# A change to a kernel

A Trainium2 kernel in Tile for eight cores. Each change is traced through the code before it is run; then its result is given, and at the end why.

## The inputs

From the reference program:

~~~python
kernel_name = 'mk_recurrent_d1_jaxref_r8_b316b1'
~~~

The reference program's inputs, by name, type and shape, before any split over the cores:

~~~text
L0_attn_u: bfloat16 [4, 256, 256]
L0_attn_W_in: bfloat16 [1156, 256]
L0_attn_W_conv: bfloat16 [640, 1, 4]
L0_attn_b_conv: bfloat16 [640]
L0_attn_dt_bias: bfloat16 [4]
L0_attn_A_log: bfloat16 [4]
L0_attn_D: bfloat16 [4]
L0_attn_norm_w: bfloat16 [512]
L0_attn_W_out: bfloat16 [256, 512]
L0_ffn_wg: bfloat16 [256, 8]
L0_ffn_fc1_w: bfloat16 [8, 256, 1024]
L0_ffn_fc1_b: bfloat16 [8, 1024]
L0_ffn_fc2_w: bfloat16 [8, 1024, 256]
L0_ffn_fc2_b: bfloat16 [8, 256]
~~~

## The kernel

This version passes the check below. Parts that the changes do not touch are left out, as marked.

~~~python
import numpy as np
import ml_dtypes
import concourse.bass as bass
import concourse.tile as tile
from concourse import mybir
from concourse.libnrt import PhysicalAddress, get_dma_mask_from_physical, logical_to_physical_core_id
BF = mybir.dt.bfloat16
F32 = mybir.dt.float32
ACT = mybir.ActivationFunctionType
ALU = mybir.AluOpType
AX = mybir.AxisListType
ET = mybir.EngineType
GROUPS = [list(range(8))]
def input_shard_spec():
    e8 = ("core_a", "core_b", "hbm")
    return {
        "L0_ffn_fc1_w": (e8, None, None),
        "L0_ffn_fc1_b": (e8, None),
        "L0_ffn_fc2_w": (e8, None, None),
        "L0_ffn_fc2_b": (e8, None),
        "L0_attn_dt_bias": ("hbm",),
        "L0_attn_A_log": ("hbm",),
# ... lines 23 to 25 left out
    }
def route(arm, r):
    chip = arm.logical - arm.logical % 8
    here = logical_to_physical_core_id(arm.logical, arm.node_id_4, trn_type="TRN2")
    there = logical_to_physical_core_id(chip + r, arm.node_id_4, trn_type="TRN2")
    pa = PhysicalAddress.from_phys(there, node_id=arm.node_id_4)
    return dict(pid=pa.pnc, routing_id=pa.rid, dma_engine_mask=get_dma_mask_from_physical(here, there))
def lanes(arm, src, dst):
    chip = arm.logical - arm.logical % 8
    a, b = (logical_to_physical_core_id(chip + r, arm.node_id_4, trn_type="TRN2") for r in (src, dst))
    return get_dma_mask_from_physical(a, b).bit_count()
def kernel(tc, ins, outs):
    nc = tc.nc
    u = ins["L0_attn_u"][:].flatten_outer_dims()
    w_in, w_conv, b_conv = ins["L0_attn_W_in"], ins["L0_attn_W_conv"], ins["L0_attn_b_conv"]
    out = outs[0]
    pt_d = nc.inline_tensor(np.eye(8, dtype=np.float32), name="ptab")
    V, S, G, T = nc.vector, nc.scalar, nc.gpsimd, nc.tensor
    with tc.sbuf_pool(name="sb", bufs=1) as sb, tc.psum_pool(name="ps", bufs=1) as ps:
        def pst(tag, name, shape=(128, 512), dtype=F32):
            return ps.tile(list(shape), dtype, name=name, tag=tag, bufs={"t": 2, "l": 1, "g": 2, "m": 3}[tag])
        def sbt(name, shape, dtype=BF):
            return sb.tile(list(shape), dtype, name=name)
        x = sbt("x", [128, 8, 256])
        ptab = sbt("ptabt", [128, 8], F32)
        xo = sbt("xo", [128, 256])
        wg = sbt("wg", [128, 2, 8])
        winx = sbt("winx", [128, 3, 256])
        winz = sbt("winz", [128, 2, 256])
        wdt = sbt("wdt", [2, 256])
# ... lines 56 to 63 left out
        b1 = sbt("b1", [128, 8])
        b2 = sbt("b2", [128, 256])
        bcv = sbt("bcv", [1, 640])
        ident = sbt("ident", [128, 128])
# ... lines 68 to 82 left out
        bcx = sbt("bcx", [128, 384])
        xr = u.rearrange("(n p) d -> p n d", p=128)
        sy = nc.sync.dma_start
        ysend = [sbt(f"ysend{q}", [128, 8, 128]) for q in range(2)]
        yrecv = [sbt(f"yrecv{q}", [128, 8, 128]) for q in range(2)]
        ssend = sbt("ssend", [128, 260])
        srecv = sbt("srecv", [128, 260])
        full = sbt("full", [128, 8, 256])
        def bc128(ap):
            return ap[:].unsqueeze(0).to_broadcast([128, 2])
        G.memset(b2[:], 0.0)
        with tc.manual_schedule(engines={ET.SP}):
            sy(out=wg[:], in_=ins["L0_ffn_wg"][:, :].rearrange("(k p) e -> p k e", p=128))
            for q in (0, 2):
                sy(out=x[:, 2 * q:2 * q + 2, :], in_=xr[:, 2 * q:2 * q + 2, :])
            sy(out=winx[:, 2, :], in_=w_in[1024:1152, :])
            sy(out=wcv[:], in_=w_conv[:, 0, :].rearrange("(t p) k -> p t k", p=128))
            pid = nc.sync.partition_id()
            par = pid % 2
            sy(out=winx[:, 0:2, :], in_=w_in[bass.ds(par * 256 + 512, 256), :].rearrange("(t p) d -> p t d", p=128))
            sy(out=alog[:], in_=bc128(ins["L0_attn_A_log"]))
            sy(out=dtb[:], in_=bc128(ins["L0_attn_dt_bias"]))
            sy(out=fc1[:], in_=ins["L0_ffn_fc1_w"][0].rearrange("(k p) h -> p k h", p=128))
            sy(out=b1[:], in_=ins["L0_ffn_fc1_b"][0].rearrange("(p m) -> p m", m=8))
            sy(out=bcv[:], in_=b_conv[:].unsqueeze(0))
            sy(out=winz[:], in_=w_in[bass.ds(par * 256, 256), :].rearrange("(t p) d -> p t d", p=128))
            sy(out=nwr[:], in_=ins["L0_attn_norm_w"][:].rearrange("(c p) -> c p", p=128))
            sy(out=wout[:], in_=ins["L0_attn_W_out"][:, :].rearrange("(t p) c -> p t c", p=128))
            sy(out=b2[0:1, :], in_=ins["L0_ffn_fc2_b"][:, :])
            sy(out=fc2[:], in_=ins["L0_ffn_fc2_w"][0].rearrange("(p m) d -> p m d", m=8))
            sy(out=dpar[:], in_=bc128(ins["L0_attn_D"]))
            sy(out=xo[:], in_=u[bass.ds(pid * 128, 128), :])
        ENG = {ET.PE, ET.Activation, ET.DVE, ET.Pool}
        with tc.manual_schedule(engines=ENG):
            for q in (1, 3):
                S.dma_start(out=x[:, 2 * q:2 * q + 2, :], in_=xr[:, 2 * q:2 * q + 2, :])
            S.preload_act_table_set("natural_log_exp_and_others")
            apid = nc.scalar.partition_id()
            apar = apid % 2
            S.dma_start(out=ptab[:], in_=pt_d[bass.ds(apid, 1), :].to_broadcast([128, 8]))
            S.dma_start(out=wdt[:], in_=w_in[bass.ds(apar * 2 + 1152, 2), :])
            V.memset(zero[:], 0.0)
            V.memset(mean_w[:], 1.0 / 256.0)
            V.memset(ones[:], 1.0)
# ... lines 127 to 144 left out
            pp = ppid % 2
            def tri(out_, in_, step, cm, op, fill, n=128):
                G.affine_select(out=out_, in_=in_, pattern=[[step, n]], compare_op=op, fill=fill, base=0, channel_multiplier=cm)
            tri(ident[:], ones[:, 0:128], -1, 1, ALU.is_equal, 0.0)
            G.iota(iota[:], pattern=[[1, 256]], base=-256, channel_multiplier=0, allow_small_or_imprecise_dtypes=True)
            tri(ustr[:], ones[:, 0:128], 1, -1, ALU.is_gt, 0.0)
            tri(lstr[:], ones[:, 0:128], -1, 1, ALU.is_gt, 0.0)
            G.tensor_scalar(out=n256[:], in0=ident[:], scalar1=-256.0, scalar2=None, op0=ALU.mult)
            tri(uif[:], ones[:, 0:128], 1, -1, ALU.is_ge, 0.0)
            t2 = sbt("t2", [128, 2])
            G.tensor_tensor(out=t2[:], in0=ident[:, 0:2], in1=ident[:, 2:4], op=ALU.add)
            G.tensor_tensor(out=t2[:], in0=t2[:], in1=ident[:, 4:6], op=ALU.add)
            sel = sbt("sel", [128, 2, 128])
            G.tensor_copy(out=sel[:], in_=t2[:].unsqueeze(2).to_broadcast([128, 2, 128]))
            G.tensor_scalar(out=maskn[:, 0:128], in0=lstr[:], scalar1=-1e30, scalar2=None, op0=ALU.mult)
            G.tensor_scalar(out=maskn[:, 256:384], in0=lstr[:], scalar1=-1e30, scalar2=None, op0=ALU.mult)
            dz = pst("m", "dz")
            def dummy(n, w=512):
                for _ in range(n):
                    T.matmul(dz[:, 0:w], zero[:, 0:128], zero[:, 0:w], start=True, stop=True)
            dummy(2)
            st = sbt("st", [128, 8, 6], F32)
            xT = sbt("xT", [128, 2, 1024])
            lg_sb = sbt("lgs", [128, 8, 10], F32)
            def x_t(q, e):
                tp = pst("t" if q < 2 else "m", f"xtp{q}", (128, 2, 256), BF)
                for k in range(2):
                    for jj in range(2):
                        T.transpose(tp[:, k, jj * 128:(jj + 1) * 128], x[:, 2 * q + jj, k * 128:(k + 1) * 128], ident[:])
                if e is S:
                    S.copy(out=xT[:, :, q * 256:(q + 1) * 256], in_=tp[:])
                else:
                    V.tensor_copy(out=xT[:, :, q * 256:(q + 1) * 256], in_=tp[:])
            def stats(j):
                V.bn_stats(out=st[:, j, :], in_=x[:, j, :])
            wmp = pst("l", "wmp", (128, 8))
            for k in range(2):
                T.matmul(wmp[:], mean_w[:], wg[:, k, :], start=(k == 0), stop=(k == 1))
            r0 = sbt("r0", [128, 2, 8], F32)
            wgo = sbt("wgo", [128, 2, 3, 8], F32)
            V.tensor_tensor(out=r0[:], in0=wg[:], in1=wmp[:].unsqueeze(1).to_broadcast([128, 2, 8]), op=ALU.subtract)
            V.tensor_copy(out=wgs[:, :, 0, 0:8], in_=r0[:])
            V.tensor_tensor(out=r0[:], in0=r0[:], in1=wgs[:, :, 0, 0:8], op=ALU.subtract)
            V.tensor_copy(out=wgs[:, :, 1, 0:8], in_=r0[:])
            V.tensor_tensor(out=wgs[:, :, 2, 0:8], in0=r0[:], in1=wgs[:, :, 1, 0:8], op=ALU.subtract)
            x_t(0, S)
            stats(0)
            stats(1)
            x_t(1, S)
            x_t(2, V)
            V.tensor_tensor(out=wgo[:], in0=wgs[:, :, :, 0:8],
                            in1=ptab[:].unsqueeze(1).unsqueeze(1).to_broadcast([128, 2, 3, 8]), op=ALU.mult)
            x_t(3, S)
            with nc.allow_low_precision("one-hot sum is exact"):
                V.tensor_reduce(out=wgs[:, :, :, 8:9], in_=wgo[:], axis=AX.X, op=ALU.add)
            stats(2)
            stats(3)
            lg = pst("l", "lg", (128, 8, 30))
            def logits(q):
                for j in (2 * q, 2 * q + 1):
                    for k in range(2):
                        T.matmul(lg[:, j, :], xT[:, k, j * 128:(j + 1) * 128], wgs[:, k].rearrange("p t e -> p (t e)"),
                                 start=(k == 0), stop=(k == 1))
            winT = sbt("winT", [128, 2, 640])
            wdT = sbt("wdT", [128, 2, 2])
            wbp = pst("t", "wbp", (128, 2, 386), BF)
            for q in range(4):
                logits(q)
            for k in range(2):
                T.transpose(wbp[:, k, 384:386], wdt[:, k * 128:(k + 1) * 128], ident[0:2, 0:2])
                T.transpose(wbp[:, k, 256:384], winx[:, 2, k * 128:(k + 1) * 128], ident[:])
            dummy(3)
            wdm = pst("m", "wdm", (128, 2))
            ss = sbt("ss", [128, 4], F32)
            sj = sbt("sj", [128, 256])
            for j in range(4, 8):
                S.activation(out=sj[:], in_=x[:, j, :], func=ACT.Square, accum_out=ss[:, j - 4:j - 3])
            S.copy(out=wdT[:], in_=wbp[:, :, 384:386])
            wdr = sbt("wdr", [128, 2, 2], F32)
            wds = sbt("wds", [128, 2, 2, 2])
            wdmS = sbt("wdmS", [128, 2], F32)
            V.tensor_reduce(out=lg_sb[:], in_=lg[:].rearrange("p n (t e) -> p n e t", t=3), axis=AX.X, op=ALU.add)
            gt = sbt("gt", [128, 8, 8])
            V.tensor_tensor(out=gt[:], in0=lg_sb[:, :, 0:8], in1=lg_sb[:, :, 8:9].to_broadcast([128, 8, 8]), op=ALU.is_gt)
            smv = lg_sb[:, 4:8, 9:10]
            V.tensor_scalar(out=st[:, 4:8, 1:2], in0=smv, scalar1=1.0 / 256.0, scalar2=None, op0=ALU.mult)
            mu = sbt("mu", [128, 8, 1], F32)
            df = sbt("df", [128, 8, 1], F32)
# ... lines 233 to 253 left out
            G.tensor_tensor(out=wdr[:], in0=wdT[:], in1=wdmS[:].unsqueeze(1).to_broadcast([128, 2, 2]), op=ALU.subtract)
            G.tensor_copy(out=wds[:, :, 0, :], in_=wdr[:])
            G.tensor_tensor(out=wds[:, :, 1, :], in0=wdr[:], in1=wds[:, :, 0, :], op=ALU.subtract)
            V.tensor_tensor(out=df[:], in0=st[:, :, 1:2], in1=st[:, :, 4:5], op=ALU.subtract)
            V.tensor_tensor(out=m2[:, 0:4], in0=st[:, 0:4, 2:3], in1=st[:, 0:4, 5:6], op=ALU.add)
            V.tensor_tensor(out=m2[:, 4:8, 0], in0=sm2[:], in1=ss[:], op=ALU.add)
            V.scalar_tensor_tensor(out=df[:], in0=df[:], scalar=64.0, in1=df[:], op0=ALU.mult, op1=ALU.mult)
            V.tensor_tensor(out=mu[:], in0=st[:, :, 1:2], in1=st[:, :, 4:5], op=ALU.add)
            posc = sbt("posc", [128, 8], F32)
            V.tensor_reduce(out=posc[:], in_=pos[:].rearrange("p s n -> p n s"), axis=AX.X, op=ALU.min)
            V.tensor_tensor(out=m2[:], in0=m2[:], in1=df[:], op=ALU.add)
            for k in range(2):
                for t in range(2):
                    T.transpose(wbp[:, k, t * 128:(t + 1) * 128], winx[:, t, k * 128:(k + 1) * 128], ident[:])
            dt_p = pst("m", "dt_p", (128, 2, 4))
            for j in range(2):
                for k in range(2):
                    T.matmul(dt_p[:, j, :], xT[:, k, bass.ds(pb * 256 + j * 128, 128)], wds[:, k].rearrange("p t h -> p (t h)"),
                             start=(k == 0), stop=(k == 1))
            S.activation(out=lv[:], in_=m2[:, :, 0], func=ACT.Ln, scale=1.0 / 256.0, bias=epst[:])
            S.activation(out=rs[:], in_=lv[:], func=ACT.Exp, scale=-0.5)
            aug = sbt("aug", [128, 8, 6])
            S.copy(out=aug[:, :, 0], in_=rs[:])
            S.copy(out=winT[:, :, 256:640], in_=wbp[:, :, 0:384])
            wcx = sbt("wcx", [128, 3, 4])
            S.copy(out=wcx[:, 2, :], in_=wcv[:, 4, :])
            S.copy(out=wcx[:, 0:2, :], in_=wcv[:, bass.ds(apar * 2, 2), :])
            S.copy(out=bcx[0:1, 0:256], in_=bcv[:, bass.ds(apar * 256, 256)])
            S.copy(out=bcx[0:1, 256:384], in_=bcv[:, 512:640])
            aexp = sbt("aexp", [128, 2], F32)
            S.activation(out=aexp[:], in_=alog[:], func=ACT.Exp)
            P = sbt("P", [128, 8, 256])
            def onehot(e, j):
                e.tensor_scalar(out=P[:, j, :], in0=iota[:], scalar1=posc[:, j:j + 1], scalar2=None, op0=ALU.is_equal)
            dps = [pst("g", f"dp{i}", (128, 256)) for i in range(2)]
            PT = sbt("PT", [128, 2, 1024])
            ptp = [pst("t" if i == 0 else "m", f"ptp{i}", (128, 1024), BF) for i in range(2)]
            def p_t(j):
                for i in range(2):
                    T.transpose(ptp[i][:, j * 128:(j + 1) * 128], P[:, j, i * 128:(i + 1) * 128], ident[:])
            def disp(j):
                for i in range(2):
                    T.matmul(dps[i][:], P[:, j, i * 128:(i + 1) * 128], x[:, j, :], start=(j == 0), stop=(j == 7))
# ... lines 297 to 305 left out
            onehot(V, 3)
            V.tensor_tensor(out=aug[:, :, 1], in0=rs[:], in1=aug[:, :, 0], op=ALU.subtract)
            V.tensor_copy(out=aug[:, :, 2], in_=nmr[:])
            onehot(V, 4)
            V.tensor_tensor(out=aug[:, :, 3], in0=nmr[:], in1=aug[:, :, 2], op=ALU.subtract)
            onehot(V, 5)
            onehot(V, 6)
            V.tensor_reduce(out=m1[:], in_=lg_sb[:, :, 0:8], axis=AX.X, op=ALU.max)
            V.tensor_reduce(out=v22(dv0), in_=dt_p[:].rearrange("p j (t h) -> p j h t", t=2), axis=AX.X, op=ALU.add)
            V.tensor_tensor(out=qd[:], in0=lg_sb[:, :, 0:9], in1=m1[:].unsqueeze(2).to_broadcast([128, 8, 9]), op=ALU.subtract)
            V.tensor_tensor(out=v22(dv), in0=v22(dv0), in1=rs[:, bass.ds(vb * 2, 2)].unsqueeze(2).to_broadcast([128, 2, 2]), op=ALU.mult)
            V.tensor_tensor(out=qd[:], in0=qd[:], in1=rs[:].unsqueeze(2).to_broadcast([128, 8, 9]), op=ALU.mult)
            V.tensor_tensor(out=v22(dv), in0=v22(dv), in1=dtb[:].unsqueeze(1).to_broadcast([128, 2, 2]), op=ALU.add)
            V.scalar_tensor_tensor(out=da[:], in0=dv[:], scalar=-1.0, in1=dv[:], op0=ALU.mult, op1=ALU.min)
            for j in range(6):
                disp(j)
            sl_p = pst("l", "sl_p", (128, 2, 4))
            for i in range(2):
                for jj in range(8):
                    T.matmul(sl_p[:, i, :], P[:, jj, i * 128:(i + 1) * 128], aug[:, jj, 0:4], start=(jj == 0), stop=(jj == 7))
            disp(6)
            disp(7)
            sl = sbt("sl", [128, 4], F32)
            ex = sbt("ex", [128, 8, 9], F32)
            S.activation(out=de[:], in_=da[:], func=ACT.Exp)
            dn = sbt("dn", [128, 2, 256])
            V.tensor_scalar(out=du[:], in0=de[:], scalar1=1.0, scalar2=None, op0=ALU.add)
            V.tensor_reduce(out=sl[:], in_=sl_p[:].rearrange("p i (a t) -> p (i a) t", t=2), axis=AX.X, op=ALU.add)
            V.tensor_scalar(out=dn[:, 0, :], in0=dps[0][:], scalar1=sl[:, 0:1], scalar2=sl[:, 1:2], op0=ALU.mult, op1=ALU.add)
            S.activation(out=ex[:], in_=qd[:], func=ACT.Exp)
            S.activation(out=dl[:], in_=du[:], func=ACT.Ln)
            S.activation(out=dn[:, 1, :], in_=dps[1][:], func=ACT.Identity, scale=sl[:, 2:3], bias=sl[:, 3:4])
            S.preload_act_table_set("gelu_and_others")
            for j in range(5):
                p_t(j)
            dT = sbt("dT", [128, 2, 256])
            dtp = pst("t", "dtp", (128, 2, 256), BF)
            for i in range(2):
                for k in range(2):
                    T.transpose(dtp[:, k, i * 128:(i + 1) * 128], dn[:, i, k * 128:(k + 1) * 128], ident[:])
            xnm = sbt("xnm", [128, 2, 256])
            def own_norm(j):
                V.tensor_scalar(out=xnm[:, j, :], in0=x[:, bass.ds(vb * 2 + j, 1), :].rearrange("p a f -> p (a f)"),
                                scalar1=rs[:, bass.ds(vb * 2 + j, 1)], scalar2=nmr[:, bass.ds(vb * 2 + j, 1)],
                                op0=ALU.mult, op1=ALU.add)
            own_norm(0)
            V.tensor_copy(out=dT[:], in_=dtp[:])
            own_norm(1)
            b1f = sbt("b1f", [128, 8], F32)
            G.tensor_copy(out=b1f[:], in_=b1[:])
            diag = sbt("diag", [128, 12, 128])
            def mk_diag(t0, t1):
                n = (t1 - t0) * 4
                G.tensor_tensor(out=diag[:, t0 * 4:t1 * 4], in0=ident[:].unsqueeze(1).to_broadcast([128, n, 128]),
                                in1=wcx[:, t0:t1].rearrange("p t k -> p (t k)").unsqueeze(2).to_broadcast([128, n, 128]), op=ALU.mult)
            mk_diag(2, 3)
            mk_diag(0, 2)
            G.memset(full[:], 0.0)
            mtp = pst("m", "mtp", (128, 2, 2, 128), BF)
            zs = sbt("zs", [128, 2, 256])
            zt = sbt("zt", [128, 2, 256])
            wzp = pst("m", "wzp", (128, 2, 256), BF)
            xmT = sbt("xmT", [128, 2, 256])
            def mamba_t():
                for j in range(2):
                    for k in range(2):
                        T.transpose(mtp[:, k, j, :], xnm[:, j, k * 128:(k + 1) * 128], ident[:])
                for k in range(2):
                    for t in range(2):
                        T.transpose(wzp[:, k, t * 128:(t + 1) * 128], winz[:, t, k * 128:(k + 1) * 128], ident[:])
            def softplus():
                V.tensor_scalar(out=dd[:], in0=du[:], scalar1=-1.0, scalar2=1e-30, op0=ALU.add, op1=ALU.add)
                V.tensor_copy(out=PT[:, 0, :], in_=ptp[0][:])
                V.reciprocal(out=dr[:], in_=dd[:])
                V.tensor_copy(out=xmT[:], in_=mtp[:].rearrange("p k j l -> p k (j l)"))
                V.tensor_copy(out=PT[:, 1, :], in_=ptp[1][:])
                V.tensor_tensor(out=dr[:], in0=dr[:], in1=de[:], op=ALU.mult)
                V.tensor_copy(out=winT[:, :, 0:256], in_=wzp[:])
                V.scalar_tensor_tensor(out=dq[:], in0=dl[:], scalar=1e-30, in1=dr[:], op0=ALU.add, op1=ALU.mult)
                V.scalar_tensor_tensor(out=dt[:], in0=dv[:], scalar=0.0, in1=dq[:], op0=ALU.max, op1=ALU.add)
                V.scalar_tensor_tensor(out=adt[:], in0=v22(dt), scalar=-1.0,
                                       in1=aexp[:].unsqueeze(1).to_broadcast([128, 2, 2]), op0=ALU.mult, op1=ALU.mult)
            adt = sbt("adt", [128, 2, 2], F32)
            def proj(ts):
                xp = pst("m", f"xp{ts[0]}", (128, 2, 256))
                for i, t in enumerate(ts):
                    for k in range(2):
                        T.matmul(xp[:, i, :], winT[:, k, 256 + t * 128:384 + t * 128], xmT[:, k, :], start=(k == 0), stop=(k == 1))
                V.tensor_copy(out=xpre[:, ts[0]:ts[0] + len(ts), 4:260], in_=xp[:, 0:len(ts), :])
# ... lines 395 to 397 left out
            hT = sbt("hT", [128, 8, 256])
            def ffn1(mm):
                hp = pst("g", f"hp{mm}", (128, 2, 256))
                for i in range(2):
                    m = mm * 2 + i
                    for k in range(2):
                        T.matmul(hp[:, i, :], fc1[:, k, m:1024:8], dT[:, k, :], start=(k == 0), stop=(k == 1))
                for i in range(2):
                    m = mm * 2 + i
                    S.activation(out=hT[:, m, :], in_=hp[:, i, :], func=ACT.Gelu, bias=b1f[:, m:m + 1])
            ffn1(0)
            for j in range(5, 8):
                p_t(j)
            ffn1(1)
            mamba_t()
            softplus()
            ffn1(2)
            ffn1(3)
            proj((2,))
            proj((0, 1))
            ads = sbt("ads", [128, 2, 3, 2])
            ar = sbt("ar", [128, 2, 2], F32)
            G.tensor_copy(out=ads[:, :, 0, :], in_=adt[:])
            G.tensor_tensor(out=ar[:], in0=adt[:], in1=ads[:, :, 0, :], op=ALU.subtract)
            G.tensor_copy(out=ads[:, :, 1, :], in_=ar[:])
            G.tensor_tensor(out=ads[:, :, 2, :], in0=ar[:], in1=ads[:, :, 1, :], op=ALU.subtract)
            e8 = sbt("e8", [128, 8, 8], F32)
            for j in range(8):
                V.max(out=e8[:, j, :], in_=ex[:, j, 0:8])
            z8 = sbt("z8", [128, 8], F32)
            V.tensor_reduce(out=z8[:], in_=ex[:, :, 0:8], axis=AX.X, op=ALU.add)
            p1 = sbt("p1", [128, 8], F32)
            gs = sbt("gs", [128, 8], F32)
            ga = sbt("ga", [128, 8], F32)
            cown = sbt("cown", [128, 2, 2], F32)
            nwc = sbt("nwc", [128, 2], F32)
            zp = pst("m", "zp", (128, 2, 256))
            for t in range(2):
                for k in range(2):
                    T.matmul(zp[:, t, :], winT[:, k, t * 128:(t + 1) * 128], xmT[:, k, :], start=(k == 0), stop=(k == 1))
            nw_p = pst("t", "nw_p", (128, 2), BF)
            T.transpose(nw_p[:], nwr[:], ident[0:2, 0:2])
            wop = pst("t", "wop", (128, 2, 256), BF)
            for c in range(2):
                for t in range(2):
                    T.transpose(wop[:, c, t * 128:(t + 1) * 128], wout[:, t, c * 128:(c + 1) * 128], ident[:])
            cc_p = pst("l", "cc_p", (128, 2, 3, 2))
            av = lambda j: ads[:, j].rearrange("p t h -> p (t h)")
            T.matmul(cc_p[:, 0].rearrange("p t h -> p (t h)"), uif[:], av(0), start=True, stop=True)
            T.matmul(cc_p[:, 1].rearrange("p t h -> p (t h)"), uif[:], av(1), start=True, stop=False)
            T.matmul(cc_p[:, 1].rearrange("p t h -> p (t h)"), ones[:, 0:128], av(0), start=False, stop=True)
            V.reciprocal(out=p1[:], in_=z8[:])
            V.tensor_tensor(out=gs[:], in0=e8[:, :, 0], in1=e8[:, :, 1], op=ALU.add)
            V.tensor_scalar(out=nwc[:], in0=nw_p[:], scalar1=128.0 ** 0.5, scalar2=None, op0=ALU.mult)
            V.tensor_tensor(out=gs[:], in0=gs[:], in1=p1[:], op=ALU.mult)
            V.tensor_tensor(out=ga[:], in0=ex[:, :, 8], in1=p1[:], op=ALU.mult)
            V.tensor_reduce(out=cown[:], in_=cc_p[:].rearrange("p j t h -> p j h t"), axis=AX.X, op=ALU.add)
            V.tensor_scalar(out=gs[:], in0=gs[:], scalar1=1e-9, scalar2=None, op0=ALU.max)
            S.activation(out=zt[:], in_=zp[:], func=ACT.Tanh, scale=0.5)
            V.reciprocal(out=gs[:], in_=gs[:])
            V.scalar_tensor_tensor(out=zs[:], in0=zt[:], scalar=1.0, in1=zp[:], op0=ALU.add, op1=ALU.mult)
            V.tensor_tensor(out=ga[:], in0=ga[:], in1=gs[:], op=ALU.mult)
            csv = csb[:, :, 0:6].rearrange("p j (t h) -> p j t h", t=3)
            cr1 = sbt("cr1", [128, 2, 2], F32)
            bias = sbt("bias", [128, 2, 2], F32)
            G.tensor_copy(out=csv[:, :, 0, :], in_=cown[:])
            G.tensor_tensor(out=cr1[:], in0=cown[:], in1=csv[:, :, 0, :], op=ALU.subtract)
            G.tensor_copy(out=csv[:, :, 1, :], in_=cr1[:])
            G.tensor_tensor(out=csv[:, :, 2, :], in0=cr1[:], in1=csv[:, :, 1, :], op=ALU.subtract)
            G.tensor_scalar(out=bias[:], in0=cown[:], scalar1=-1.0, scalar2=None, op0=ALU.mult)
            dph = sbt("dph", [128, 2], F32)
            G.tensor_scalar(out=dph[:], in0=dpar[:], scalar1=0.5, scalar2=None, op0=ALU.mult)
            dI = sbt("dI", [128, 2, 128])
            G.tensor_tensor(out=dI[:], in0=ident[:].unsqueeze(1).to_broadcast([128, 2, 128]),
                            in1=dph[:].unsqueeze(2).to_broadcast([128, 2, 128]), op=ALU.mult)
            bcp = pst("m", "bcp", (128, 256))
            for k in range(4):
                T.matmul(bcp[:], diag[:, 8 + k, :], xpre[:, 2, 1 + k:257 + k], start=(k == 0), stop=False)
            T.matmul(bcp[:], bcx[:, 256:384], ones[:], start=False, stop=True)
            cp = pst("m", "cp", (128, 2, 256))
            for t in range(2):
                for k in range(4):
                    T.matmul(cp[:, t, :], diag[:, t * 4 + k, :], xpre[:, t, 1 + k:257 + k], start=(k == 0), stop=False)
                T.matmul(cp[:, t, :], bcx[:, t * 128:(t + 1) * 128], ones[:], start=False, stop=True)
            S.activation(out=th[:, 2, :], in_=bcp[:], func=ACT.Tanh, scale=0.5)
            V.tensor_copy(out=aug[:, :, 4], in_=ga[:])
            V.tensor_tensor(out=aug[:, :, 5], in0=ga[:], in1=aug[:, :, 4], op=ALU.subtract)
            for i in range(2):
                V.scalar_tensor_tensor(out=bc[:, i, :], in0=th[i * 64:(i + 1) * 64, 2, :], scalar=1.0, in1=bcp[i * 64:(i + 1) * 64, :],
                                       op0=ALU.add, op1=ALU.mult)
            woT = sbt("woT", [128, 2, 256])
            for c in range(2):
# ... lines 490 to 493 left out
            for i in range(2):
                for j in range(8):
                    T.matmul(gc_p[:, i, :], P[:, j, i * 128:(i + 1) * 128], aug[:, j, 4:6], start=(j == 0), stop=(j == 7))
            ct_p = pst("t", "ct_p", (128, 2, 128), BF)
            for j in range(2):
                T.transpose(ct_p[:, j, :], csb[:, j], ident[:])
# ... lines 500 to 504 left out
            eo = sbt("eo", [128, 2, 256])
            def ffn2(i):
                ep = pst("g", f"ep{i}", (128, 256))
                T.matmul(ep[:], ones[:, 0:128], b2[:], start=True, stop=False)
                for m in range(8):
                    T.matmul(ep[:], hT[:, m, i * 128:(i + 1) * 128], fc2[:, m, :], start=False, stop=(m == 7))
                if i == 0:
                    V.tensor_scalar(out=eo[:, i, :], in0=ep[:], scalar1=gc[:, i:i + 1], scalar2=None, op0=ALU.mult)
                else:
                    S.activation(out=eo[:, i, :], in_=ep[:], func=ACT.Copy, scale=gc[:, i:i + 1])
# ... lines 515 to 520 left out
            E = sbt("E", [128, 2, 384])
# ... lines 522 to 532 left out
            xtk = sbt("xtk", [128, 4, 128])
            V.tensor_tensor(out=xtk[:], in0=xkp[:], in1=dt[:].unsqueeze(2).to_broadcast([128, 4, 128]), op=ALU.mult)
            ffn2(1)
            MT = sbt("MT", [128, 2, 384])
# ... lines 537 to 539 left out
            for h in range(2):
                T.matmul(y_p[:, h, :], dI[:, h, :], xc[:, h, :], start=True, stop=False)
                T.matmul(y_p[:, h, :], xtk[:, h, :], MT[:, h, 0:256], start=False, stop=False)
                T.matmul(y_p[:, h, 128:256], xtk[:, 2 + h, :], MT[:, h, 256:384], start=False, stop=True)
            gT = sbt("gT", [128, 2, 256])
            V.tensor_tensor(out=gT[:], in0=y_p[:], in1=zs[:], op=ALU.mult)
            def scatter(q):
                ev = [(0, 4, "g", S), (4, 6, "g", S), (6, 8, "t", V)]
                for a, b, tag, e in ev:
                    yp = pst(tag, f"yp{q}{a}", (128, b - a, 128))
                    for j in range(a, b):
                        for c in range(2):
                            T.matmul(yp[:, j - a, :], PT[:, c, j * 128:(j + 1) * 128], eo[:, c, q * 128:(q + 1) * 128],
                                     start=(c == 0), stop=(c == 1))
                    if e is V:
                        V.tensor_copy(out=ysend[q][:, a:b, :], in_=yp[:])
                    else:
                        S.copy(out=ysend[q][:, a:b, :], in_=yp[:])
            gsq = sbt("gsq", [128, 2, 256])
            scatter(0)
            V.tensor_tensor(out=gsq[:], in0=gT[:], in1=gT[:], op=ALU.mult)
            so_p = pst("m", "so_p", (128, 256))
            mo_p = pst("t", "mo_p", (128, 1))
            for c in range(2):
                T.matmul(so_p[:], gT[:, c, bass.ds((1 - pp) * 128, 128)], woT[:, c, :], start=(c == 0), stop=(c == 1))
            S.copy(out=ssend[:, 0:256], in_=so_p[:])
            scatter(1)
            for c in range(2):
                T.matmul(mo_p[:], gsq[:, c, bass.ds((1 - pp) * 128, 128)], ones[:, 0:1], start=(c == 0), stop=(c == 1))
            V.memset(ssend[:, 258:260], 0.0)
            V.tensor_copy(out=ssend[:, 256:257], in_=mo_p[:])
            V.tensor_tensor(out=ssend[:, 257:258], in0=mo_p[:], in1=ssend[:, 256:257], op=ALU.subtract)
        with tc.collective(replica_groups=GROUPS, shared_outs=[yrecv[0][:], yrecv[1][:], srecv[:]], sems=4, stream="a") as cc:
            ya, yb, pair, done = cc.sems
            n = cc.remote_dma_broadcast_einops(yrecv[0][:], ysend[0][:], remote_sem=ya, rearrange="R p S f -> S p R f")
            for arm in tc.SwitchCoreId([ET.Pool]):
# ... lines 576 to 624 left out
~~~

## The check

Each version is built for the chip and then run in the instruction-level simulator with its race detector on. The run must end, and the outputs must be finite and agree with the reference within bounds. A version can fail by a data race, a semaphore race, a deadlock, NaN or inf, wrong values, a read of memory that it has not written, or a refusal by the build. The simulator fills memory that was never written with NaN and refuses most reads of bytes that still belong to an earlier tile. Tile gives a tile its slot at its first write; tiles of one tag take their slots in the order in which the code first writes them, while other ready work may be reordered; a deadlock over slots is found when the kernel is built.

## Change 1, to the kernel above

~~~diff
--- before.py
+++ after.py
@@ -92,13 +92,14 @@
             return ap[:].unsqueeze(0).to_broadcast([128, 2])
         G.memset(b2[:], 0.0)
         with tc.manual_schedule(engines={ET.SP}):
-            sy(out=wg[:], in_=ins["L0_ffn_wg"][:, :].rearrange("(k p) e -> p k e", p=128))
-            for q in (0, 2):
+            for q in range(4):
                 sy(out=x[:, 2 * q:2 * q + 2, :], in_=xr[:, 2 * q:2 * q + 2, :])
+            pid = nc.sync.partition_id()
+            sy(out=ptab[:], in_=pt_d[bass.ds(pid, 1), :].to_broadcast([128, 8]))
+            par = pid % 2
+            sy(out=wdt[:], in_=w_in[bass.ds(par * 2 + 1152, 2), :])
             sy(out=winx[:, 2, :], in_=w_in[1024:1152, :])
             sy(out=wcv[:], in_=w_conv[:, 0, :].rearrange("(t p) k -> p t k", p=128))
-            pid = nc.sync.partition_id()
-            par = pid % 2
             sy(out=winx[:, 0:2, :], in_=w_in[bass.ds(par * 256 + 512, 256), :].rearrange("(t p) d -> p t d", p=128))
             sy(out=alog[:], in_=bc128(ins["L0_attn_A_log"]))
             sy(out=dtb[:], in_=bc128(ins["L0_attn_dt_bias"]))
@@ -114,13 +115,10 @@
             sy(out=xo[:], in_=u[bass.ds(pid * 128, 128), :])
         ENG = {ET.PE, ET.Activation, ET.DVE, ET.Pool}
         with tc.manual_schedule(engines=ENG):
-            for q in (1, 3):
-                S.dma_start(out=x[:, 2 * q:2 * q + 2, :], in_=xr[:, 2 * q:2 * q + 2, :])
             S.preload_act_table_set("natural_log_exp_and_others")
+            S.dma_start(out=wg[:], in_=ins["L0_ffn_wg"][:, :].rearrange("(k p) e -> p k e", p=128))
             apid = nc.scalar.partition_id()
             apar = apid % 2
-            S.dma_start(out=ptab[:], in_=pt_d[bass.ds(apid, 1), :].to_broadcast([128, 8]))
-            S.dma_start(out=wdt[:], in_=w_in[bass.ds(apar * 2 + 1152, 2), :])
             V.memset(zero[:], 0.0)
             V.memset(mean_w[:], 1.0 / 256.0)
             V.memset(ones[:], 1.0)
@@ -158,6 +156,8 @@
             G.tensor_copy(out=sel[:], in_=t2[:].unsqueeze(2).to_broadcast([128, 2, 128]))
             G.tensor_scalar(out=maskn[:, 0:128], in0=lstr[:], scalar1=-1e30, scalar2=None, op0=ALU.mult)
             G.tensor_scalar(out=maskn[:, 256:384], in0=lstr[:], scalar1=-1e30, scalar2=None, op0=ALU.mult)
+            notme = sbt("notme", [128, 8], F32)
+            G.tensor_scalar(out=notme[:], in0=ptab[:], scalar1=-1.0, scalar2=1.0, op0=ALU.mult, op1=ALU.add)
             dz = pst("m", "dz")
             def dummy(n, w=512):
                 for _ in range(n):
@@ -177,19 +177,19 @@
                     V.tensor_copy(out=xT[:, :, q * 256:(q + 1) * 256], in_=tp[:])
             def stats(j):
                 V.bn_stats(out=st[:, j, :], in_=x[:, j, :])
+            x_t(0, S)
             wmp = pst("l", "wmp", (128, 8))
             for k in range(2):
                 T.matmul(wmp[:], mean_w[:], wg[:, k, :], start=(k == 0), stop=(k == 1))
             r0 = sbt("r0", [128, 2, 8], F32)
             wgo = sbt("wgo", [128, 2, 3, 8], F32)
+            stats(0)
+            stats(1)
             V.tensor_tensor(out=r0[:], in0=wg[:], in1=wmp[:].unsqueeze(1).to_broadcast([128, 2, 8]), op=ALU.subtract)
             V.tensor_copy(out=wgs[:, :, 0, 0:8], in_=r0[:])
             V.tensor_tensor(out=r0[:], in0=r0[:], in1=wgs[:, :, 0, 0:8], op=ALU.subtract)
             V.tensor_copy(out=wgs[:, :, 1, 0:8], in_=r0[:])
             V.tensor_tensor(out=wgs[:, :, 2, 0:8], in0=r0[:], in1=wgs[:, :, 1, 0:8], op=ALU.subtract)
-            x_t(0, S)
-            stats(0)
-            stats(1)
             x_t(1, S)
             x_t(2, V)
             V.tensor_tensor(out=wgo[:], in0=wgs[:, :, :, 0:8],
@@ -199,6 +199,7 @@
                 V.tensor_reduce(out=wgs[:, :, :, 8:9], in_=wgo[:], axis=AX.X, op=ALU.add)
             stats(2)
             stats(3)
+            dummy(1, 256)
             lg = pst("l", "lg", (128, 8, 30))
             def logits(q):
                 for j in (2 * q, 2 * q + 1):
@@ -213,7 +214,7 @@
             for k in range(2):
                 T.transpose(wbp[:, k, 384:386], wdt[:, k * 128:(k + 1) * 128], ident[0:2, 0:2])
                 T.transpose(wbp[:, k, 256:384], winx[:, 2, k * 128:(k + 1) * 128], ident[:])
-            dummy(3)
+            dummy(4)
             wdm = pst("m", "wdm", (128, 2))
             ss = sbt("ss", [128, 4], F32)
             sj = sbt("sj", [128, 256])
@@ -266,10 +267,6 @@
                 for t in range(2):
                     T.transpose(wbp[:, k, t * 128:(t + 1) * 128], winx[:, t, k * 128:(k + 1) * 128], ident[:])
             dt_p = pst("m", "dt_p", (128, 2, 4))
-            for j in range(2):
-                for k in range(2):
-                    T.matmul(dt_p[:, j, :], xT[:, k, bass.ds(pb * 256 + j * 128, 128)], wds[:, k].rearrange("p t h -> p (t h)"),
-                             start=(k == 0), stop=(k == 1))
             S.activation(out=lv[:], in_=m2[:, :, 0], func=ACT.Ln, scale=1.0 / 256.0, bias=epst[:])
             S.activation(out=rs[:], in_=lv[:], func=ACT.Exp, scale=-0.5)
             aug = sbt("aug", [128, 8, 6])
@@ -287,7 +284,6 @@
                 e.tensor_scalar(out=P[:, j, :], in0=iota[:], scalar1=posc[:, j:j + 1], scalar2=None, op0=ALU.is_equal)
             dps = [pst("g", f"dp{i}", (128, 256)) for i in range(2)]
             PT = sbt("PT", [128, 2, 1024])
-            ptp = [pst("t" if i == 0 else "m", f"ptp{i}", (128, 1024), BF) for i in range(2)]
             def p_t(j):
                 for i in range(2):
                     T.transpose(ptp[i][:, j * 128:(j + 1) * 128], P[:, j, i * 128:(i + 1) * 128], ident[:])
@@ -317,8 +313,14 @@
             V.tensor_tensor(out=qd[:], in0=qd[:], in1=rs[:].unsqueeze(2).to_broadcast([128, 8, 9]), op=ALU.mult)
             V.tensor_tensor(out=v22(dv), in0=v22(dv), in1=dtb[:].unsqueeze(1).to_broadcast([128, 2, 2]), op=ALU.add)
             V.scalar_tensor_tensor(out=da[:], in0=dv[:], scalar=-1.0, in1=dv[:], op0=ALU.mult, op1=ALU.min)
-            for j in range(6):
+            for j in range(4):
                 disp(j)
+            for j in range(2):
+                for k in range(2):
+                    T.matmul(dt_p[:, j, :], xT[:, k, bass.ds(pb * 256 + j * 128, 128)], wds[:, k].rearrange("p t h -> p (t h)"),
+                             start=(k == 0), stop=(k == 1))
+            disp(4)
+            disp(5)
             sl_p = pst("l", "sl_p", (128, 2, 4))
             for i in range(2):
                 for jj in range(8):
@@ -336,6 +338,7 @@
             S.activation(out=dl[:], in_=du[:], func=ACT.Ln)
             S.activation(out=dn[:, 1, :], in_=dps[1][:], func=ACT.Identity, scale=sl[:, 2:3], bias=sl[:, 3:4])
             S.preload_act_table_set("gelu_and_others")
+            ptp = [pst("t" if i == 0 else "l", f"ptp{i}", (128, 1024), BF) for i in range(2)]
             for j in range(5):
                 p_t(j)
             dT = sbt("dT", [128, 2, 256])
@@ -343,6 +346,21 @@
             for i in range(2):
                 for k in range(2):
                     T.transpose(dtp[:, k, i * 128:(i + 1) * 128], dn[:, i, k * 128:(k + 1) * 128], ident[:])
+            b1f = sbt("b1f", [128, 8], F32)
+            G.tensor_copy(out=b1f[:], in_=b1[:])
+            diag = sbt("diag", [128, 12, 128])
+            def mk_diag(t0, t1):
+                n = (t1 - t0) * 4
+                G.tensor_tensor(out=diag[:, t0 * 4:t1 * 4], in0=ident[:].unsqueeze(1).to_broadcast([128, n, 128]),
+                                in1=wcx[:, t0:t1].rearrange("p t k -> p (t k)").unsqueeze(2).to_broadcast([128, n, 128]), op=ALU.mult)
+            mk_diag(2, 3)
+            oth = sbt("oth", [128, 8, 8], F32)
+            om = sbt("om", [128, 8], F32)
+            z8 = sbt("z8", [128, 8], F32)
+            gs = sbt("gs", [128, 8], F32)
+            ga = sbt("ga", [128, 8], F32)
+            G.tensor_tensor(out=oth[:], in0=ex[:, :, 0:8], in1=notme[:].unsqueeze(1).to_broadcast([128, 8, 8]), op=ALU.mult)
+            mk_diag(0, 2)
             xnm = sbt("xnm", [128, 2, 256])
             def own_norm(j):
                 V.tensor_scalar(out=xnm[:, j, :], in0=x[:, bass.ds(vb * 2 + j, 1), :].rearrange("p a f -> p (a f)"),
@@ -351,15 +369,14 @@
             own_norm(0)
             V.tensor_copy(out=dT[:], in_=dtp[:])
             own_norm(1)
-            b1f = sbt("b1f", [128, 8], F32)
-            G.tensor_copy(out=b1f[:], in_=b1[:])
-            diag = sbt("diag", [128, 12, 128])
-            def mk_diag(t0, t1):
-                n = (t1 - t0) * 4
-                G.tensor_tensor(out=diag[:, t0 * 4:t1 * 4], in0=ident[:].unsqueeze(1).to_broadcast([128, n, 128]),
-                                in1=wcx[:, t0:t1].rearrange("p t k -> p (t k)").unsqueeze(2).to_broadcast([128, n, 128]), op=ALU.mult)
-            mk_diag(2, 3)
-            mk_diag(0, 2)
+            V.tensor_reduce(out=z8[:], in_=ex[:, :, 0:8], axis=AX.X, op=ALU.add)
+            V.tensor_reduce(out=om[:], in_=oth[:], axis=AX.X, op=ALU.max)
+            G.tensor_tensor(out=gs[:], in0=ex[:, :, 8], in1=om[:], op=ALU.add)
+            G.tensor_scalar(out=z8[:], in0=z8[:], scalar1=1e-9, scalar2=None, op0=ALU.mult)
+            G.tensor_tensor(out=gs[:], in0=gs[:], in1=z8[:], op=ALU.max)
+            G.tensor_tensor(out=ga[:], in0=ex[:, :, 8], in1=gs[:], op=ALU.divide)
+            G.tensor_copy(out=aug[:, :, 4], in_=ga[:])
+            G.tensor_tensor(out=aug[:, :, 5], in0=ga[:], in1=aug[:, :, 4], op=ALU.subtract)
             G.memset(full[:], 0.0)
             mtp = pst("m", "mtp", (128, 2, 2, 128), BF)
             zs = sbt("zs", [128, 2, 256])
@@ -378,7 +395,6 @@
                 V.tensor_copy(out=PT[:, 0, :], in_=ptp[0][:])
                 V.reciprocal(out=dr[:], in_=dd[:])
                 V.tensor_copy(out=xmT[:], in_=mtp[:].rearrange("p k j l -> p k (j l)"))
-                V.tensor_copy(out=PT[:, 1, :], in_=ptp[1][:])
                 V.tensor_tensor(out=dr[:], in0=dr[:], in1=de[:], op=ALU.mult)
                 V.tensor_copy(out=winT[:, :, 0:256], in_=wzp[:])
                 V.scalar_tensor_tensor(out=dq[:], in0=dl[:], scalar=1e-30, in1=dr[:], op0=ALU.add, op1=ALU.mult)
@@ -411,6 +427,7 @@
             ffn1(1)
             mamba_t()
             softplus()
+            S.copy(out=PT[:, 1, :], in_=ptp[1][:])
             ffn1(2)
             ffn1(3)
             proj((2,))
@@ -421,14 +438,6 @@
             G.tensor_tensor(out=ar[:], in0=adt[:], in1=ads[:, :, 0, :], op=ALU.subtract)
             G.tensor_copy(out=ads[:, :, 1, :], in_=ar[:])
             G.tensor_tensor(out=ads[:, :, 2, :], in0=ar[:], in1=ads[:, :, 1, :], op=ALU.subtract)
-            e8 = sbt("e8", [128, 8, 8], F32)
-            for j in range(8):
-                V.max(out=e8[:, j, :], in_=ex[:, j, 0:8])
-            z8 = sbt("z8", [128, 8], F32)
-            V.tensor_reduce(out=z8[:], in_=ex[:, :, 0:8], axis=AX.X, op=ALU.add)
-            p1 = sbt("p1", [128, 8], F32)
-            gs = sbt("gs", [128, 8], F32)
-            ga = sbt("ga", [128, 8], F32)
             cown = sbt("cown", [128, 2, 2], F32)
             nwc = sbt("nwc", [128, 2], F32)
             zp = pst("m", "zp", (128, 2, 256))
@@ -446,17 +455,10 @@
             T.matmul(cc_p[:, 0].rearrange("p t h -> p (t h)"), uif[:], av(0), start=True, stop=True)
             T.matmul(cc_p[:, 1].rearrange("p t h -> p (t h)"), uif[:], av(1), start=True, stop=False)
             T.matmul(cc_p[:, 1].rearrange("p t h -> p (t h)"), ones[:, 0:128], av(0), start=False, stop=True)
-            V.reciprocal(out=p1[:], in_=z8[:])
-            V.tensor_tensor(out=gs[:], in0=e8[:, :, 0], in1=e8[:, :, 1], op=ALU.add)
             V.tensor_scalar(out=nwc[:], in0=nw_p[:], scalar1=128.0 ** 0.5, scalar2=None, op0=ALU.mult)
-            V.tensor_tensor(out=gs[:], in0=gs[:], in1=p1[:], op=ALU.mult)
-            V.tensor_tensor(out=ga[:], in0=ex[:, :, 8], in1=p1[:], op=ALU.mult)
             V.tensor_reduce(out=cown[:], in_=cc_p[:].rearrange("p j t h -> p j h t"), axis=AX.X, op=ALU.add)
-            V.tensor_scalar(out=gs[:], in0=gs[:], scalar1=1e-9, scalar2=None, op0=ALU.max)
             S.activation(out=zt[:], in_=zp[:], func=ACT.Tanh, scale=0.5)
-            V.reciprocal(out=gs[:], in_=gs[:])
             V.scalar_tensor_tensor(out=zs[:], in0=zt[:], scalar=1.0, in1=zp[:], op0=ALU.add, op1=ALU.mult)
-            V.tensor_tensor(out=ga[:], in0=ga[:], in1=gs[:], op=ALU.mult)
             csv = csb[:, :, 0:6].rearrange("p j (t h) -> p j t h", t=3)
             cr1 = sbt("cr1", [128, 2, 2], F32)
             bias = sbt("bias", [128, 2, 2], F32)
@@ -480,8 +482,6 @@
                     T.matmul(cp[:, t, :], diag[:, t * 4 + k, :], xpre[:, t, 1 + k:257 + k], start=(k == 0), stop=False)
                 T.matmul(cp[:, t, :], bcx[:, t * 128:(t + 1) * 128], ones[:], start=False, stop=True)
             S.activation(out=th[:, 2, :], in_=bcp[:], func=ACT.Tanh, scale=0.5)
-            V.tensor_copy(out=aug[:, :, 4], in_=ga[:])
-            V.tensor_tensor(out=aug[:, :, 5], in0=ga[:], in1=aug[:, :, 4], op=ALU.subtract)
             for i in range(2):
                 V.scalar_tensor_tensor(out=bc[:, i, :], in0=th[i * 64:(i + 1) * 64, 2, :], scalar=1.0, in1=bcp[i * 64:(i + 1) * 64, :],
                                        op0=ALU.add, op1=ALU.mult)
@@ -543,6 +543,10 @@
                 T.matmul(y_p[:, h, 128:256], xtk[:, 2 + h, :], MT[:, h, 256:384], start=False, stop=True)
             gT = sbt("gT", [128, 2, 256])
             V.tensor_tensor(out=gT[:], in0=y_p[:], in1=zs[:], op=ALU.mult)
+            gsq = sbt("gsq", [128, 2, 256])
+            so_p = pst("m", "so_p", (128, 256))
+            mo_p = pst("t", "mo_p", (128, 1))
+            V.tensor_tensor(out=gsq[:], in0=gT[:], in1=gT[:], op=ALU.mult)
             def scatter(q):
                 ev = [(0, 4, "g", S), (4, 6, "g", S), (6, 8, "t", V)]
                 for a, b, tag, e in ev:
@@ -555,20 +559,16 @@
                         V.tensor_copy(out=ysend[q][:, a:b, :], in_=yp[:])
                     else:
                         S.copy(out=ysend[q][:, a:b, :], in_=yp[:])
-            gsq = sbt("gsq", [128, 2, 256])
             scatter(0)
-            V.tensor_tensor(out=gsq[:], in0=gT[:], in1=gT[:], op=ALU.mult)
-            so_p = pst("m", "so_p", (128, 256))
-            mo_p = pst("t", "mo_p", (128, 1))
             for c in range(2):
                 T.matmul(so_p[:], gT[:, c, bass.ds((1 - pp) * 128, 128)], woT[:, c, :], start=(c == 0), stop=(c == 1))
             S.copy(out=ssend[:, 0:256], in_=so_p[:])
-            scatter(1)
             for c in range(2):
                 T.matmul(mo_p[:], gsq[:, c, bass.ds((1 - pp) * 128, 128)], ones[:, 0:1], start=(c == 0), stop=(c == 1))
             V.memset(ssend[:, 258:260], 0.0)
             V.tensor_copy(out=ssend[:, 256:257], in_=mo_p[:])
             V.tensor_tensor(out=ssend[:, 257:258], in0=mo_p[:], in1=ssend[:, 256:257], op=ALU.subtract)
+            scatter(1)
         with tc.collective(replica_groups=GROUPS, shared_outs=[yrecv[0][:], yrecv[1][:], srecv[:]], sems=4, stream="a") as cc:
             ya, yb, pair, done = cc.sems
             n = cc.remote_dma_broadcast_einops(yrecv[0][:], ysend[0][:], remote_sem=ya, rearrange="R p S f -> S p R f")
~~~

### Trace

1. The hunks, in order.
- SP loads: `wg` leaves SP; `x` chunks 1 and 3, `ptab` and `wdt` join it. `pid` and `par` move earlier.
- ACT loads: the `x` chunks, `ptab` and `wdt` leave; `wg` joins.
- Pool: new `notme` [128,8] F32 from `ptab`.
- `x_t(0, S)`, `stats(0)` and `stats(1)` move ahead of the `wgs` split; `wmp` follows the first transposes.
- `dummy(1, 256)` is added and `dummy(3)` becomes `dummy(4)` (tile `dz`, tag "m").
- The four `dt_p` matmuls leave their place after `dt_p = pst(...)`.
- The `ptp` creation moves later; `ptp[1]` goes from tag "m" to tag "l".
- The `dt_p` matmuls reappear after `disp(0..3)`.
- `b1f`, `diag` and `mk_diag` move up; new `oth`, `om`; `z8`, `gs`, `ga` are recomputed, partly on Pool; `aug[:, :, 4:6]` is now written by Pool.
- The copy of `ptp[1]` moves from V to S after `softplus()`.
- The old `e8`/`p1` gate code is removed.
- `gsq`, `so_p` and `mo_p` are set up earlier; `scatter(1)` moves to the end.

2. Loads. Are all bytes still written? The SP loop q = 0,1,2,3 covers `x[:, 0:2]`, `2:4`, `4:6`, `6:8`. `pid` is defined before the `ptab` load, `par` before the `wdt` load. `apid` and `apar` remain for `wcx` and `bcx`. `wg` is loaded whole by ACT. Plain copies are legal on both SP and ACT as HWDGE queues, per the Trainium skill on DMA. Tile orders the readers by semaphore. Closed.

3. `notme`: Pool reads `ptab`, an SBUF tile loaded by SP, and computes -ptab + 1. Pool touches no PSUM here. Closed.

4. Reordered `wmp`. PE order is `dummy(2)`, `x_t(0)`, `wmp`, `x_t(1)`, `x_t(2)`, `x_t(3)`, `dummy(1)`, `logits`. Tag "l" has one slot: `lg` must wait for the last reader of `wmp`, the first `r0` subtract on V. V runs `stats(0)`, `stats(1)`, `r0`, then the copy of `xtp2`. None of these needs `lg`, so no cycle arises. The added dummies write `dz`, still live for the later `dummy(4)`; repeated writes to it are on PE alone. Closed.

5. `dt_p`. Who writes its bytes before the first read? The tile is created by `dt_p = pst("m", "dt_p", (128, 2, 4))`, and a `tile()` call writes nothing. The old matmuls directly below it are deleted. Walking down from there: the ACT chain, `onehot`, `dps`, the left-out lines 297 to 305, then `onehot(V, 3)` at line 306. The printed V lines follow:
- 313 `V.tensor_reduce(out=m1[:], ...)`
- 314 `V.tensor_reduce(out=v22(dv0), in_=dt_p[:].rearrange("p j (t h) -> p j h t", t=2), ...)`
- 315 and 316, `qd` and `v22(dv)` from `v22(dv0)`
- 317 to 319, `qd`, the `dtb` add and `da`.

The diff hunk starting at old line 317 puts the new matmuls after line 319, below `for j in range(4): disp(j)`.

6. Does any hunk move line 314 below the new matmuls? The hunk before it covers the `ptp` removal near `def p_t`; the next begins at line 317. Line 314 lies between and is unchanged. The left-out lines 297 to 305 are also untouched by the diff; in the passing version the printed matmuls supplied all of `dt_p`, and nothing printed writes it now before line 314.

7. Can dependency tracking repair the order? Dependencies come from the order of accesses as traced. Line 314 is traced first, so no earlier write exists for it to wait on. The matmuls for j = 0,1 and k = 0,1, traced afterwards, become later writes that must follow the read. V and PE are both in `ENG` of the manual schedule, so V takes line 314 in its written order. First trip: the read covers `dt_p[:, 0:2, 0:4]`, 32 bytes per partition, with zero matmuls into the tile. Last trip: the matmuls fill these bytes after `dv0` has been used.

8. What would the read find? A tile gets its slot at its first write, and that has not happened at line 314. Tag "m" has three slots already used by `dz`, `xtp2`, `xtp3` and `wdm`, so the bytes belong to earlier tiles or were never given to `dt_p`. The simulator refuses such a read. A builder that refuses a read of a slotless tile, or that makes the slot wait on the matmuls while they wait on the read, would report the same fault under another name; the printed lines do not decide that.

9. `ptp[1]` in tag "l". Its first write is `p_t(0)`, after `sl_p`, whose reader is the V reduce into `sl`. Its last reader is `S.copy(out=PT[:, 1, :], ...)`, behind `ffn1(1)` on ACT and after `p_t(7)` on PE. `cc_p`, the next printed "l" tile, is written after `zp`. [128,1024] bf16 is 2048 bytes, one bank. `ptp[0]` is read by V in another bank, so the two copies do not collide under the bank rule of the Trainium skill on PSUM. No cycle.

10. Gate rewrite. `oth` reads `ex` written by ACT; `om` on V waits for `oth`; `gs` on Pool waits for `om`; `z8` is written by V, then scaled by Pool. Pool issues `oth` before `gs`, and V issues `om` without needing `gs`, so there is no circle. The denominator is max(own + largest other, 1e-9 × sum), the old formula with the sum factored out whenever the core's expert is in the top two. It is positive for finite exponentials. `aug[:, :, 4]` and `5` are written before the `gc_p` matmuls. Whether Pool takes `ALU.divide` the Trainium skill does not say; it stays a small open risk.

11. Tail. `gsq` is written before the `mo_p` matmuls. Tag "t" is now used in the order of `scatter(0)`'s yp, `mo_p`, `scatter(1)`'s yp, and V reads them in that order. `so_p` is written before its copy on ACT. Both `ysend` tiles are filled before the collective. Closed.

12. Weighing. One fault holds on every schedule: line 314 reads `dt_p` before any matmul writes it. It poisons `dv`, `da` and `dt` if not refused outright. The forecast is a read of memory not written, or still another tile's; a build deadlock or refusal is the lesser alternative.

Verdict before the run: it reads memory that it has not written, or goes out of bounds (chance of passing: 3 in 100).

### Result

The version was refused by the build.

~~~text
AssertionError: tensor_tensor on nc.gpsimd: max with in0 dt.float32, in1 dt.float32 and out dt.float32 has no Pool-engine datapath: with a floating-point out the Pool engine runs only pow, or add, subtract and mult on floating-point inputs (neuron-cc: NCC_IBIR766 "the Pool engine only supports pow/add/subtract/mult for float TensorTensor", or NCC_IXCG966 / NCC_IXCG083 when in0 is a 32- or 64-bit integer); use nc.vector.tensor_tensor
~~~

## Trying a fix

The message refuses `max` on `nc.gpsimd`: its three `dt.float32` entries are `gs`, `z8` and `gs` in `G.tensor_tensor(out=gs[:], in0=gs[:], in1=z8[:], op=ALU.max)`, which the gate rewrite added. Pool's `tensor_tensor` takes only pow, add, subtract and mult with float output, so the `ALU.divide` into `ga` below it is the same slip, left open by step 10. A repair must compute the floor and the quotient with supported operations. Vector takes `max` and `V.reciprocal`, both already used in the old gate; Pool then multiplies `ex[:, :, 8]` by the reciprocal. The fault of steps 5 to 8 also stands: the `dv0` reduce precedes the writes of `dt_p`. Moving `disp(0..3)` and the four matmuls above that read supplies the writes and keeps the new PE order.

~~~diff
--- before.py
+++ after.py
@@ -308,4 +308,10 @@
             onehot(V, 6)
             V.tensor_reduce(out=m1[:], in_=lg_sb[:, :, 0:8], axis=AX.X, op=ALU.max)
+            for j in range(4):
+                disp(j)
+            for j in range(2):
+                for k in range(2):
+                    T.matmul(dt_p[:, j, :], xT[:, k, bass.ds(pb * 256 + j * 128, 128)], wds[:, k].rearrange("p t h -> p (t h)"),
+                             start=(k == 0), stop=(k == 1))
             V.tensor_reduce(out=v22(dv0), in_=dt_p[:].rearrange("p j (t h) -> p j h t", t=2), axis=AX.X, op=ALU.add)
             V.tensor_tensor(out=qd[:], in0=lg_sb[:, :, 0:9], in1=m1[:].unsqueeze(2).to_broadcast([128, 8, 9]), op=ALU.subtract)
@@ -314,10 +320,4 @@
             V.tensor_tensor(out=v22(dv), in0=v22(dv), in1=dtb[:].unsqueeze(1).to_broadcast([128, 2, 2]), op=ALU.add)
             V.scalar_tensor_tensor(out=da[:], in0=dv[:], scalar=-1.0, in1=dv[:], op0=ALU.mult, op1=ALU.min)
-            for j in range(4):
-                disp(j)
-            for j in range(2):
-                for k in range(2):
-                    T.matmul(dt_p[:, j, :], xT[:, k, bass.ds(pb * 256 + j * 128, 128)], wds[:, k].rearrange("p t h -> p (t h)"),
-                             start=(k == 0), stop=(k == 1))
             disp(4)
             disp(5)
@@ -374,6 +374,7 @@
             G.tensor_tensor(out=gs[:], in0=ex[:, :, 8], in1=om[:], op=ALU.add)
             G.tensor_scalar(out=z8[:], in0=z8[:], scalar1=1e-9, scalar2=None, op0=ALU.mult)
-            G.tensor_tensor(out=gs[:], in0=gs[:], in1=z8[:], op=ALU.max)
-            G.tensor_tensor(out=ga[:], in0=ex[:, :, 8], in1=gs[:], op=ALU.divide)
+            V.tensor_tensor(out=gs[:], in0=gs[:], in1=z8[:], op=ALU.max)
+            V.reciprocal(out=gs[:], in_=gs[:])
+            G.tensor_tensor(out=ga[:], in0=ex[:, :, 8], in1=gs[:], op=ALU.mult)
             G.tensor_copy(out=aug[:, :, 4], in_=ga[:])
             G.tensor_tensor(out=aug[:, :, 5], in0=ga[:], in1=aug[:, :, 4], op=ALU.subtract)
~~~

Pool keeps only add, subtract, mult and copies in the float gate chain, and `dt_p` is written before its reduce. The new handoffs run from Pool's `gs` and `z8` to Vector and back to Pool for `ga`; each waits only for earlier work, so no circle arises. `disp(0..3)` needs `onehot` 0 to 3, of which 0 to 2 likely stand in left-out lines above. Remaining risks are a left-out user of the removed gate tiles and slot order; neither looks probable. Chance of passing: 82 in 100.

The patched version passed the check.

The run confirms the two repairs together: the build accepts the version and the simulated outputs agree with the reference; it was not run on a chip. The patch cures the fault and keeps the change's order on PE. It gives up only the max and the divide on Pool, for two handoffs through Vector. No run tested the `dt_p` move alone, and the place of `onehot` 0 to 2 was a guess at left-out lines.

## Why change 1 failed

The rule comes from the message: with a floating-point output, Pool's `tensor_tensor` has a short list of operators, and a maximum or a quotient is not on it. Before the change the gate's sums, products, floor and reciprocals ran on V, so the rule never met them.

`dt_p` rests on a second rule: of the writes to its bytes, Tile in straight code makes a read wait only for those traced before it. The old matmuls stood above the reduce. The build stopped at the operator, so no run shows what that read alone would have brought.

On a chip. The build refuses this version, so no program exists and nothing reaches a chip.

The trace in hindsight. Step 10 went wrong. It followed the order of `oth`, `om`, `gs` and `z8`, but the only operator it questioned was `ALU.divide`, left as "a small open risk". It passed over `ALU.max` on `G` one line above. The code gave a warning: every `G.tensor_tensor` printed in the passing kernel uses add, subtract or mult, while max and divide are new on that engine. The rule itself is in the message.

Steps 5 to 8 found a real defect in the order of the code, and the patched version reverses that order. What the check would have said of it alone was not run. Step 12 ranked it first, although an operator refused while instructions are being made ends the build before any run.

To carry over. When elementwise work is moved to Pool, check the operator of each float `tensor_tensor` against what Pool accepts (by this message pow, add, subtract and mult), before tracing its order.
